# A change to a kernel

A Trainium2 kernel in raw Bass. Each change is traced through the code before it is run; then its result is given, and at the end why.

## The inputs

From the reference program:

~~~python
kernel_name = 'mk_decoder_preln_d1_seqx_r8_7b2801'
~~~

The reference program's inputs, by name, type and shape:

~~~text
x: float32 [128, 64, 128]
ctx_1024: float32 [128, 64, 128]
L0_attn_Wq: float32 [128, 128]
L0_attn_Wk: float32 [8, 128]
L0_attn_Wv: float32 [8, 128]
L0_xattn_Wi0: float32 [512, 256]
L0_xattn_Wh0: float32 [512, 128]
L0_xattn_bi0: float32 [512]
L0_xattn_bh0: float32 [512]
L0_xattn_Wi1: float32 [512, 128]
L0_xattn_Wh1: float32 [512, 128]
L0_xattn_bi1: float32 [512]
L0_xattn_bh1: float32 [512]
L0_xattn_Wq: float32 [128, 128]
L0_xattn_Wo: float32 [128, 256]
L0_xattn_bo: float32 [128]
L0_ffn_router_W: float32 [128, 8]
L0_ffn_router_b: float32 [8]
L0_ffn_W1: float32 [8, 128, 512]
L0_ffn_b1: float32 [8, 512]
L0_ffn_W2: float32 [8, 512, 128]
L0_ffn_b2: float32 [8, 128]
~~~

## The kernel

This version passes the check below. Parts that the changes do not touch are left out, as marked.

~~~python
from contextlib import ExitStack
import concourse.bass as bass
from concourse import mybir
F32 = mybir.dt.float32
F16 = mybir.dt.float16
BF16 = mybir.dt.bfloat16
I32 = mybir.dt.int32
U32 = mybir.dt.uint32
ALU = mybir.AluOpType
ACT = mybir.ActivationFunctionType
AX = mybir.AxisListType
P = 128
B, T, D = 128, 64, 128
NPAIR = B // 2
NH, DK = 16, 8
HG = 4
EPS = 1e-5
GB = B // 2
GP = GB // 2
NE, FF = 8, 512
FC = FF // P
WIDE = 512 // GP
PAD = (WIDE - 4) // 2
NSPLIT = 24
S = 4096.0
NT = B * T // P + NE
WX0, WA0, WH0, WI1, WH1 = 0, 4, 8, 12, 16
def wait(eng, semaphore, value):
    if not (isinstance(value, int) and value <= 0):
        eng.wait_ge(semaphore, value)
def decoder_kernel(nc, x, ctxT, wqT, wkT, wvT, wi0T, wh0T, bi0, bh0, wi1T, wh1T, bi1, bh1,
                   xwq, woT, bo, rw, rb, w1, b1, w2, b2, out):
    x1_dram = nc.dram_tensor("x1_scratch", [B, T, D], F32, kind="Internal").ap()
    xs_dram = nc.dram_tensor("sorted_x", [NT * P, D], F32, kind="Internal").ap()
    ys_dram = nc.dram_tensor("sorted_y", [NT * P, D], F32, kind="Internal").ap()
    with ExitStack() as persist:
        block_sems = []
        def sem(name):
            block_sems.append(nc.alloc_semaphore(name=name))
            return block_sems[-1]
        def clear_semaphores():
            nc.clear_and_free_semaphores(block_sems)
            nc.all_engine_barrier()
            block_sems.clear()
        def sbp(name, shape, dt=F32):
            return persist.enter_context(nc.sbuf_tensor(name, shape, dt))
        ident = sbp("ident", [P, P])
        ones = sbp("ones", [P, P])
        pm = sbp("pm", [P, 2])
        X = sbp("X", [P, NPAIR * D])
        Xp = X[:, :].rearrange("p (n d) -> p n d", d=D)
        XA = X[:, :].rearrange("p (t b) -> p t b", b=B)
        s_const = sem("s_const")
        recurrence_ctx = ExitStack()
        def sbr(name, shape, dt=F32):
            return recurrence_ctx.enter_context(nc.sbuf_tensor(name, shape, dt))
        KH = sbr("KH", [P, 2, B * T], F16)
        VH = sbr("VH", [P, 2, NPAIR, D], F16)
        XT = sbr("XT", [P, 2, T, B], F16)
        WL = sbr("WL", [P, 20, 2, P], F16)
        WO2 = sbr("WO2", [P, 2, P], F16)
        BL = sbr("BL", [P, 2, 4 * P], BF16)
        onesb = sbr("onesb", [P, GB], BF16)
        II = sbr("II", [P, 64])
# ... lines 65 to 69 left out
        wq_sb = sbr("wq_sb", [P, P])
        wk_sb = sbr("wk_sb", [P, DK])
        wv_sb = sbr("wv_sb", [P, DK])
        S0, S1, SK, SV, I0, I1, IK, IV = range(8)
        with ExitStack() as c1:
            def sb(name, shape, dt=F32):
                return c1.enter_context(nc.sbuf_tensor(name, shape, dt))
            def ps(name, shape, dt=F32):
                return c1.enter_context(nc.psum_tensor(name, shape, dt))
            CT = XT[:, :, :, :].rearrange("p a t b -> p (a t b)").bitcast(F32)
# ... lines 80 to 116 left out
            with nc.Block() as block:
                @block.sync
                def _(sync):
                    sync.dma_start(CT, ctxT).then_inc(s_ctx, 16)
                    sync.dma_start(xwq_sb[:, :], xwq).then_inc(s_wo, 16)
                    sync.dma_start(wo_sb[:, :, :], woT.rearrange("(a p) n -> p a n", a=2)).then_inc(s_wo, 16)
                    sync.dma_start(wq_sb[:, :], wqT).then_inc(s_wo, 16)
                    sync.dma_start(wk_sb[:, :], wkT).then_inc(s_wo, 16)
                    sync.dma_start(wv_sb[:, :], wvT).then_inc(s_wo, 16)
                    sync.dma_start(bo_sb[:, :], bo.rearrange("(p a) -> p a", a=1)).then_inc(s_wo, 16)
                    sync.dma_start(Xp, x.rearrange("(n two) t d -> (two t) n d", two=2)).then_inc(s_x, 16)
                    sync.wait_ge(s_x, 16)
# ... lines 129 to 155 left out
                def _(pool):
                    pool.memset(bb[:, :, :], 0.0).then_inc(s_bz, 1)
                    pool.memset(ident[:, :], 0.0).then_inc(s_const, 1)
                    pool.memset(ones[:, :], 1.0).then_inc(s_const, 1)
                    pool.memset(II[:, :], 0.0).then_inc(s_const, 1)
                    pool.memset(rowm[:, :], 0.0).then_inc(s_const, 1)
                    pool.memset(onesb[:, :], 1.0).then_inc(s_const, 1)
                    pool.wait_ge(s_const, 5)
                    pool.affine_select(out=ident[:, :], in_=ident[:, :], compare_op=ALU.not_equal, fill=1.0,
                                       base=0, pattern=[[-1, P]], channel_multiplier=1).then_inc(s_const, 1)
                    pool.affine_select(out=II[:, :], in_=II[:, :], compare_op=ALU.not_equal, fill=1.0,
# ... lines 167 to 173 left out
                def _(pe):
                    pe.wait_ge(s_const, 9)
                    pe.wait_ge(v_mx, 8)
                    nc.tensor.transpose(psS[0:8, 0:P], mx[:, :], ident[:, :]).then_inc(p_sc, 1)
                    pe.wait_ge(v_sc, 2)
                    nc.tensor.matmul(psS[:, 128:136], ones[0:8, :], dg[:, :], start=True, stop=True).then_inc(p_sc, 1)
# ... lines 180 to 193 left out
                def _(dve):
                    dve.wait_ge(s_w, 64)
                    nc.vector.tensor_reduce(mx[:, 0:1], wl32[:, 0:12 * P], AX.X, ALU.max,
                                            apply_absolute_value=True).then_inc(v_mx, 1)
                    nc.vector.tensor_reduce(mx[:, 1:2], wl32[:, 12 * P:], AX.X, ALU.max,
                                            apply_absolute_value=True).then_inc(v_mx, 1)
                    dve.wait_ge(s_wo, 96)
                    nc.vector.tensor_reduce(mx[:, 2:3], xwq_sb[:, :], AX.X, ALU.max,
                                            apply_absolute_value=True).then_inc(v_mx, 1)
                    nc.vector.tensor_reduce(mx[:, 3:4], wo_sb[:, :, :], AX.XY, ALU.max,
                                            apply_absolute_value=True).then_inc(v_mx, 1)
                    for k, w in enumerate((wq_sb, wk_sb, wv_sb)):
                        nc.vector.tensor_reduce(mx[:, 5 + k:6 + k], w[:, :], AX.X, ALU.max,
                                                apply_absolute_value=True).then_inc(v_mx, 1)
                    dve.wait_ge(s_ctx, 16)
                    nc.vector.tensor_reduce(mx[:, 4:5], CT, AX.X, ALU.max,
                                            apply_absolute_value=True).then_inc(v_mx, 1)
                    dve.wait_ge(p_sc, 1)
                    nc.vector.tensor_reduce(mxr[:, :], psS[0:8, 0:P], AX.X, ALU.max).then_inc(v_sc, 1)
                    dve.wait_ge(v_sc, 1)
                    nc.vector.tensor_scalar(dg[:, :], ident[0:8, 0:8], mxr[:, 0:1], None, ALU.mult).then_inc(v_sc, 1)
                    dve.wait_ge(p_sc, 2)
                    n = 2
                    def step(ins):
                        nonlocal n
                        n += 1
                        ins.then_inc(v_sc, 1)
                        dve.wait_ge(v_sc, n)
                    step(nc.vector.tensor_scalar(gm[:, :], psS[:, 128:136], 1e-12, 1e12, ALU.max, ALU.min))
                    step(nc.vector.tensor_scalar(pw[:, :].bitcast(I32), gm[:, :].bitcast(I32), 0x7F800000, None,
                                                 ALU.bitwise_and))
                    step(nc.vector.tensor_scalar(tmp[:, 0:2], pw[:, 0:2], 2.0 ** -13, None, ALU.mult))
                    step(nc.vector.scalar_tensor_tensor(tmp[:, 2:3], pw[:, 4:5], 2.0 ** -6, pw[:, 2:3],
                                                        ALU.mult, ALU.mult))
                    step(nc.vector.tensor_scalar(tmp[:, 4:5], pw[:, 4:5], 2.0 ** -8, 2.0 ** -6, ALU.max, ALU.mult))
                    step(nc.vector.tensor_tensor(tmp[:, 3:4], tmp[:, 4:5], pw[:, 3:4], ALU.mult))
                    step(nc.vector.reciprocal(sc[:, 0:4], tmp[:, 0:4]))
# ... lines 231 to 233 left out
                    dve.wait_ge(s_const, 9)
                    nc.vector.tensor_reduce(pm[:, :], ident[:, :].rearrange("p (h k) -> p h k", h=2), AX.X,
                                            ALU.add).then_inc(v_pm, 1)
                    dve.wait_ge(v_pm, 1)
                    nc.vector.tensor_scalar(
                        smask[:, :].rearrange("p (n h k) -> p n h k", h=2, k=2),
                        pm[:, :].unsqueeze(1).unsqueeze(3).broadcast_to([P, GP, 2, 2]),
                        sc[:, IK:IK + 1], None, ALU.mult).then_inc(v_b, 1)
                    nc.vector.tensor_reduce(par[:, 0:1], ident[0:64, 0:64:2], AX.X, ALU.add).then_inc(v_b, 1)
                    nc.vector.tensor_reduce(par[:, 1:2], ident[0:64, 1:64:2], AX.X, ALU.add).then_inc(v_b, 1)
                    dve.wait_ge(v_b, 3)
                    nc.vector.tensor_scalar(pmask[:, :, :], par[:, :].unsqueeze(2).broadcast_to([64, 2, 64]),
# ... lines 246 to 249 left out
                    def step2(ins):
                        nonlocal n2
                        n2 += 1
                        ins.then_inc(v_b, 1)
                        dve.wait_ge(v_b, n2)
# ... lines 255 to 286 left out
        with ExitStack() as c2:
            def sb(name, shape, dt=F32):
                return c2.enter_context(nc.sbuf_tensor(name, shape, dt))
            def ps(name, shape, dt=F32):
                return c2.enter_context(nc.psum_tensor(name, shape, dt))
            QA = 4
            DOWN = 2.0 ** -18
            wrep = sb("wrep", [P, QA + 1, HG, 4, DK])
            wst = sb("wst", [P, 2, QA + 1, P], F16)
            wvs = sb("wvs", [P, 2, DK], F16)
            m4 = sb("m4", [P, 4])
            lo = sb("lo", [P, 2])
            s2 = sb("s2", [P, 8])
            pmv = sb("pmv", [P, 2])
            ob = sb("ob", [P, 2, 2, DK])
            st6 = sb("st6", [P, NPAIR, 6])
            mv = sb("mv", [P, NPAIR, 2])
# ... lines 304 to 309 left out
            QS = sb("QS", [P, 2, 512], F16)
            KS = sb("KS", [P, 2, P], F16)
            VB = sb("VB", [P, 2, 2, 2, DK])
            pmx = sb("pmx", [P, 2, NH])
            pr = sb("pr", [P, 2, NH, 64])
            prT = sb("prT", [P, 8, P])
            pv = sb("pv", [P, 512])
            rden = sb("rden", [P, NH])
            yv = sb("yv", [P, NH, DK])
            psSc = ps("psSc", [P, 4, 512])
            psQ = ps("psQ", [P, 512])
            psK = ps("psK", [P, 512])
            psT = ps("psT", [P, 2, 512])
            v_c = sem("v_c")
            v_s2 = sem("v_s2")
            a_w2 = sem("a_w2")
            v_w2 = sem("v_w2")
            v_st = sem("v_st")
            a_sd = sem("a_sd")
            v_rs = sem("v_rs")
            v_xn = sem("v_xn")
            p_xt = sem("p_xt")
            a_xh = sem("a_xh")
            v_xl = sem("v_xl")
            p_q = sem("p_q")
            a_hq = sem("a_hq")
            v_qs = sem("v_qs")
            v_vb = sem("v_vb")
            p_s = sem("p_s")
            v_m = sem("v_m")
            v_sub = sem("v_sub")
            a_ex = sem("a_ex")
            p_pt = sem("p_pt")
            a_pt = sem("a_pt")
            p_o = sem("p_o")
            a_o = sem("a_o")
            p_ot = sem("p_ot")
            v_rd = sem("v_rd")
            v_y = sem("v_y")
            v_x1 = sem("v_x1")
            def has(n):
                return not isinstance(n, int) or 0 <= n < NPAIR
            def run_steps(eng, step):
                for i in range(-3, 2):
                    step(i, i % 2)
                with eng.Fori(2, NPAIR - 5, 2) as i:
                    step(i, 0)
                    step(i + 1, 1)
                for i in range(NPAIR - 4, NPAIR + 1):
                    step(i, i % 2)
            with nc.Block() as block:
                @block.tensor
                def _(pe):
                    pe.wait_ge(v_c, 5)
                    pe.wait_ge(v_w2, QA + 2)
                    def split3(out, w, x, first=0):
                        for k, (a, b) in enumerate(((0, 0), (1, 0), (0, 1))):
                            mm = nc.tensor.matmul(out, w(a), x(b), start=(k == 0), stop=(k == 2))
                        return mm
                    def scores(n, u):
                        for a in range(QA):
                            for b in range(2):
                                for g in range(4):
                                    mm = nc.tensor.matmul(
                                        psSc[64 * b:64 * b + 64, g, 64 * a:64 * a + 64],
                                        QS[32 * g:32 * g + 32, u, a * P + 64 * b:a * P + 64 * b + 64],
                                        KS[32 * g:32 * g + 32, u, 64 * b:64 * b + 64],
                                        start=True, stop=True)
                        return mm
                    def step(i, u):
                        if has(i + 2):
                            n = i + 2
                            pe.wait_ge(v_xn, n + 1)
                            wait(pe, v_qs, n)
                            wait(pe, v_vb, n - 1)
                            nc.tensor.transpose(psK[:, 0:P], xn[:, u, :], ident[:, :]).then_inc(p_xt, 1)
                        if has(i + 1):
                            n = i + 1
                            pe.wait_ge(v_qs, n + 1)
                            wait(pe, v_sub, n)
                            scores(n, 1 - u).then_inc(p_s, 1)
                        if has(i - 1):
                            n = i - 1
                            pe.wait_ge(a_o, n + 1)
                            for k in range(4):
                                mm = nc.tensor.transpose(psT[:, 1, k * P:(k + 1) * P], pv[:, k * P:(k + 1) * P], ident[:, :])
                            mm.then_inc(p_ot, 1)
                        if has(i):
                            pe.wait_ge(a_ex, i + 1)
                            for hp in range(8):
                                if hp == 4:
                                    wait(pe, v_y, 2 * i)
                                mm = nc.tensor.transpose(psT[:, hp // 4, (hp % 4) * P:(hp % 4 + 1) * P],
                                                         pr[:, u, 2 * hp:2 * hp + 2, :].rearrange("p h k -> p (h k)"),
                                                         ident[:, :])
                                if hp % 4 == 3:
                                    mm.then_inc(p_pt, 1)
                        if has(i + 2):
                            n = i + 2
                            pe.wait_ge(a_xh, n + 1)
                            pe.wait_ge(v_xl, n + 1)
                            for a in range(QA):
                                split3(psQ[:, a * P:(a + 1) * P], lambda k: wst[:, k, a, :], lambda k: xh[:, u, k, :])
                            mm = split3(psK[:, P:2 * P], lambda k: wst[:, k, QA, :], lambda k: xh[:, u, k, :])
                        if has(i + 1):
                            for b in range(2):
                                for h in range(2):
                                    mm = split3(psK[64 * h:64 * h + 64, 2 * P + DK * b:2 * P + DK * (b + 1)],
                                                lambda k: xh[:, 1 - u, k, 64 * b:64 * b + 64], lambda k: wvs[:, k, :])
                        if has(i + 2) or has(i + 1):
                            mm.then_inc(p_q, 1)
                        if has(i):
                            pe.wait_ge(v_vb, i + 1)
                            for half in range(2):
                                pe.wait_ge(a_pt, 2 * i + half + 1)
                                for w, c0 in ((VB[:, u, :, :, :], 0), (ob[:, :, :, :], 256)):
                                    for j in range(4):
                                        mm = nc.tensor.matmul(psT[32 * j:32 * j + 32, 0, c0 + half * P:c0 + (half + 1) * P],
                                                              w.rearrange("p a b d -> p (a b d)"), prT[:, 4 * half + j, :],
                                                              start=True, stop=True)
                            mm.then_inc(p_o, 1)
                    run_steps(pe, step)
                @block.scalar
                def _(act):
                    act.wait_ge(v_st, 2 * NPAIR + 1)
                    nc.scalar.activation(sd[:, :], sd[:, :], ACT.Sqrt).then_inc(a_sd, 1)
                    act.wait_ge(v_s2, 6)
                    act.wait_ge(v_c, 5)
                    for a in range(QA + 1):
                        nc.scalar.activation(wst[:, 0, a, :], wrep[:, a, :, :, :].rearrange("p g r d -> p (g r d)"), ACT.Copy,
                                             scale=s2[:, a // QA:a // QA + 1]).then_inc(a_w2, 1)
                    nc.scalar.activation(wvs[:, 0, :], wv_sb[:, :], ACT.Copy, scale=s2[:, 2:3]).then_inc(a_w2, 1)
                    def step(i, u):
                        if has(i - 1):
                            n = i - 1
                            act.wait_ge(p_o, n + 1)
                            wait(act, p_ot, n)
                            nc.scalar.activation(pv[:, :], psT[:, 0, :], ACT.Copy).then_inc(a_o, 1)
                        if has(i + 2):
                            n = i + 2
                            act.wait_ge(p_xt, n + 1)
                            nc.scalar.activation(xh[:, u, 0, :], psK[:, 0:P], ACT.Copy, scale=S).then_inc(a_xh, 1)
                        if has(i):
                            wait(act, p_o, i)
                            for k in range(2):
                                act.wait_ge(p_pt, 2 * i + k + 1)
                                nc.scalar.activation(prT[:, 4 * k:4 * k + 4, :].rearrange("p n t -> p (n t)"),
                                                     psT[:, k, :], ACT.Copy).then_inc(a_pt, 1)
                        if has(i + 2):
                            n = i + 2
                            act.wait_ge(p_q, n + 1)
                            wait(act, v_qs, n)
                            nc.scalar.activation(hq[:, :], psQ[:, :], ACT.Copy, scale=lo[:, 0:1]).then_inc(a_hq, 1)
                            nc.scalar.activation(hk[:, :], psK[:, P:2 * P], ACT.Copy, scale=lo[:, 1:2]).then_inc(a_hq, 1)
                        if has(i + 1):
                            act.wait_ge(v_sub, i + 2)
                            pn = pr[:, 1 - u, :, :].rearrange("p h k -> p (h k)")
                            nc.scalar.activation(pn, pn, ACT.Exp, scale=s2[:, 3:4]).then_inc(a_ex, 1)
                    run_steps(act, step)
                @block.vector
                def _(dve):
                    nc.vector.tensor_copy(
                        wrep[:, 0:QA, :, :, :].rearrange("p a g r d -> p (a g) r d"),
                        wq_sb[:, :].rearrange("p (h d) -> p h d", d=DK).unsqueeze(2).broadcast_to([P, NH, 4, DK])).then_inc(v_c, 1)
                    nc.vector.tensor_copy(
                        wrep[:, QA, :, :, :].rearrange("p g r d -> p (g r) d"),
                        wk_sb[:, :].unsqueeze(1).broadcast_to([P, 16, DK])).then_inc(v_c, 1)
                    nc.vector.tensor_reduce(m4[:, :], ident[:, :].rearrange("p (g r d) -> p r g d", g=4, r=4),
                                            AX.XY, ALU.add).then_inc(v_c, 1)
                    for b in range(2):
                        nc.vector.tensor_copy(ob[:, b, :, :], pm[:, :].unsqueeze(2).broadcast_to([P, 2, DK])).then_inc(v_c, 1)
                    dve.wait_ge(v_c, 5)
                    nc.vector.tensor_scalar(s2[:, 5:8], pw[:, 5:8], 2.0 ** -13, None, ALU.mult).then_inc(v_s2, 1)
                    dve.wait_ge(v_s2, 1)
                    nc.vector.reciprocal(s2[:, 0:3], s2[:, 5:8]).then_inc(v_s2, 1)
                    nc.vector.scalar_tensor_tensor(s2[:, 3:4], pw[:, 5:6], 2.0 ** -14 * DK ** -0.5, pw[:, 6:7],
                                                   ALU.mult, ALU.mult).then_inc(v_s2, 1)
                    nc.vector.tensor_scalar(s2[:, 4:5], pw[:, 7:8], 2.0 ** -13 / S, None, ALU.mult).then_inc(v_s2, 1)
                    dve.wait_ge(v_s2, 4)
                    nc.vector.tensor_scalar(pmv[:, :], pm[:, :], s2[:, 4:5], None, ALU.mult).then_inc(v_s2, 1)
                    nc.vector.tensor_tensor(lo[:, 0:1], m4[:, 2:3], m4[:, 3:4], ALU.add).then_inc(v_c, 1)
                    nc.vector.tensor_tensor(lo[:, 1:2], m4[:, 1:2], m4[:, 3:4], ALU.add).then_inc(v_c, 1)
                    dve.wait_ge(v_c, 7)
                    nc.vector.tensor_scalar(lo[:, :], lo[:, :], DOWN, None, ALU.mult).then_inc(v_s2, 1)
                    for n in range(NPAIR):
                        nc.vector.bn_stats(st6[:, n, :], Xp[:, n, :]).then_inc(v_st, 1)
                    for n in range(NPAIR):
                        dve.wait_ge(v_st, n + 1)
                        nc.vector.bn_aggr(mv[:, n, :], st6[:, n, :]).then_inc(v_st, 1)
                    dve.wait_ge(v_st, 2 * NPAIR)
                    nc.vector.tensor_scalar(sd[:, :], mv[:, :, 1], EPS, None, ALU.add).then_inc(v_st, 1)
                    for a in range(QA + 1):
                        dve.wait_ge(a_w2, a + 1)
                        nc.vector.scalar_tensor_tensor(wst[:, 1, a, :], wrep[:, a, :, :, :].rearrange("p g r d -> p (g r d)"),
                                                       s2[:, a // QA:a // QA + 1], wst[:, 0, a, :],
                                                       ALU.mult, ALU.subtract).then_inc(v_w2, 1)
                    dve.wait_ge(a_w2, QA + 2)
                    nc.vector.scalar_tensor_tensor(wvs[:, 1, :], wv_sb[:, :], s2[:, 2:3], wvs[:, 0, :],
                                                   ALU.mult, ALU.subtract).then_inc(v_w2, 1)
                    dve.wait_ge(a_sd, 1)
                    nc.vector.reciprocal(rs[:, :], sd[:, :]).then_inc(v_rs, 1)
                    dve.wait_ge(v_rs, 1)
                    dve.wait_ge(v_s2, 6)
                    mvf = mv[:, :, :].rearrange("p n k -> p (n k)")
                    def step(i, u):
                        if has(i + 2):
                            n = i + 2
                            dve.wait_ge(a_xh, n + 1)
                            nc.vector.scalar_tensor_tensor(xh[:, u, 1, :], psK[:, 0:P], S, xh[:, u, 0, :],
                                                           ALU.mult, ALU.subtract).then_inc(v_xl, 1)
                        if has(i + 3):
                            n = i + 3
                            wait(dve, p_xt, n - 1)
                            nc.vector.tensor_scalar(xn[:, 1 - u, :], X[:, bass.ds(n * D, D)], mvf[:, bass.ds(n * 2, 1)],
                                                    rs[:, bass.ds(n, 1)], ALU.subtract, ALU.mult).then_inc(v_xn, 1)
                        if has(i - 1):
                            n = i - 1
                            dve.wait_ge(p_ot, n + 1)
                            for b in range(2):
                                q = slice(64 * b, 64 * b + 64)
                                nc.vector.reciprocal(
                                    rden[q, :].rearrange("p (k h) -> p k h", h=2),
                                    psT[q, 1, 256:512].rearrange("p (k b h d) -> p k b h d", b=2, h=2, d=DK)[:, :, b, :, 0]
                                ).then_inc(v_rd, 1)
                            dve.wait_ge(v_rd, 2 * n + 2)
                            for b in range(2):
                                q = slice(64 * b, 64 * b + 64)
                                nc.vector.tensor_tensor(
                                    yv[q, :, :].rearrange("p (k h) d -> p k h d", h=2),
                                    psT[q, 1, 0:256].rearrange("p (k b h d) -> p k b h d", b=2, h=2, d=DK)[:, :, b, :, :],
                                    rden[q, :].rearrange("p (k h) -> p k h", h=2).unsqueeze(3).broadcast_to([64, 8, 2, DK]),
                                    ALU.mult).then_inc(v_y, 1)
                        if has(i + 1):
                            n = i + 1
                            dve.wait_ge(p_s, n + 1)
                            sv = psSc[:, :, 0:256].rearrange("p g (a k) -> p g a k", a=QA)
                            mxv = pmx[:, 1 - u, :].rearrange("p (g a) -> p g a", g=4)
                            nc.vector.tensor_reduce(mxv, sv, AX.X, ALU.max).then_inc(v_m, 1)
                        if has(i + 1):
                            n = i + 1
                            dve.wait_ge(v_m, n + 1)
                            wait(dve, p_pt, 2 * (n - 1))
                            nc.vector.tensor_tensor(pr[:, 1 - u, :, :].rearrange("p (g a) k -> p g a k", g=4), sv,
                                                    mxv.unsqueeze(3).broadcast_to([P, 4, QA, 64]),
                                                    ALU.subtract).then_inc(v_sub, 1)
                        if has(i - 1):
                            n = i - 1
                            dve.wait_ge(v_y, 2 * n + 2)
                            xrow = X[:, bass.ds(n * D, D)].rearrange("p (a g d) -> p a g d", a=QA, g=4)
                            nc.vector.tensor_tensor(xrow, xrow, yv[:, :, :].rearrange("p (g a) d -> p a g d", g=4),
                                                    ALU.add).then_inc(v_x1, 1)
                        if has(i + 2):
                            n = i + 2
                            dve.wait_ge(a_hq, 2 * n + 2)
                            nc.vector.scalar_tensor_tensor(KS[:, u, :], psK[:, P:2 * P], DOWN, hk[:, :],
                                                           ALU.mult, ALU.subtract)
                            nc.vector.scalar_tensor_tensor(QS[:, u, :], psQ[:, :], DOWN, hq[:, :],
                                                           ALU.mult, ALU.subtract).then_inc(v_qs, 1)
                        if has(i + 1):
                            n = i + 1
                            dve.wait_ge(p_q, n + 2)
                            wait(dve, p_o, n - 1)
                            nc.vector.tensor_tensor(
                                VB[:, 1 - u, :, :, :],
                                psK[:, 256:272].rearrange("p (b d) -> p b d", b=2).unsqueeze(2).broadcast_to([P, 2, 2, DK]),
                                pmv[:, :].unsqueeze(1).unsqueeze(3).broadcast_to([P, 2, 2, DK]),
                                ALU.mult).then_inc(v_vb, 1)
                    run_steps(dve, step)
        clear_semaphores()
        with ExitStack() as c3:
            def sb(name, shape, dt=F32):
                return c3.enter_context(nc.sbuf_tensor(name, shape, dt))
            st6 = sb("st6b", [P, NPAIR, 6])
            mv = sb("mvb", [P, NPAIR, 2])
            sd = sb("sdb", [P, NPAIR])
            rs = sb("rsb", [P, NPAIR])
            xn = sb("xnb", [P, 8, D])
            psX = c3.enter_context(nc.psum_tensor("psX", [P, 2, 512], F32))
            s_x1 = sem("s_x1")
            v_st = sem("v_st3")
            a_sd = sem("a_sd3")
            v_rs = sem("v_rs3")
            v_xn = sem("v_xn3")
            p_xt = sem("p_xt3")
            a_xt = sem("a_xt3")
            v_xt = sem("v_xt3")
            v_st3z = sem("v_st3z")
            NC4 = NPAIR // 4
            with nc.Block() as block:
                @block.sync
                def _(sync):
                    sync.dma_start(x1_dram.rearrange("(n two) t d -> (two t) n d", two=2), Xp).then_inc(s_x1, 16)
                    sync.wait_ge(s_x1, 16)
                @block.tensor
                def _(pe):
                    for c in range(NC4):
                        if c >= 2:
                            pe.wait_ge(v_xt, c - 1)
                        for n in range(4):
                            pe.wait_ge(v_xn, 4 * c + n + 1)
                            mm = nc.tensor.transpose(psX[:, c % 2, n * P:(n + 1) * P], xn[:, (4 * c + n) % 8, :], ident[:, :])
                        mm.then_inc(p_xt, 1)
                def parts(part, c):
                    return XT[:, part, :, 8 * c:8 * c + 8].rearrange("p t b -> p b t")
                @block.scalar
                def _(act):
                    act.wait_ge(v_st3z, 1)
                    nc.scalar.activation(sd[:, :], sd[:, :], ACT.Sqrt).then_inc(a_sd, 1)
                    for c in range(NC4):
                        act.wait_ge(p_xt, c + 1)
                        nc.scalar.activation(parts(0, c), psX[:, c % 2, :].rearrange("p (b t) -> p b t", t=T),
                                             ACT.Copy, scale=S).then_inc(a_xt, 1)
                @block.vector
# ... lines 623 to 647 left out
        with ExitStack() as c4:
            def sb(name, shape, dt=F32):
                return c4.enter_context(nc.sbuf_tensor(name, shape, dt))
            class Group:
                pass
            G = []
            for g in range(2):
# ... lines 655 to 675 left out
                ps = lambda n: c4.enter_context(nc.psum_tensor(f"{n}_{t}", [P, 512], F32))
# ... lines 677 to 711 left out
            def run_halves(half, eng):
                half(G[0], None, 0, None)
                half(G[1], G[0], 0, 0)
                half(G[0], G[1], 1, 0)
                with eng.Fori(1, T - 1) as t:
                    half(G[1], G[0], t, t)
                    half(G[0], G[1], t + 1, t)
                half(G[1], G[0], T - 1, T - 1)
                half(None, G[1], None, T - 1)
            with nc.Block() as block:
                @block.sync
                def _(sync):
                    sync.wait_ge(v_zt, 1)
                    for k in range(NT // 8):
                        sync.dma_start(xs_dram[k * 8 * P:(k + 1) * 8 * P, :].rearrange("(p j) d -> p (j d)", j=8),
                                       zt[:, :]).then_inc(d_z, 16)
                    sync.wait_ge(d_z, 16 * (NT // 8))
                @block.tensor
                def _(pe):
                    pe.wait_ge(s_zero, 18)
                    def gates(q, layer, blk, mov, parts=((0, 0), (1, 0), (0, 1))):
                        for j in range(4):
                            for w, m in parts:
                                mm = nc.tensor.matmul(q.z[layer][:, j * GB:(j + 1) * GB], WL[:, blk + j, w, :],
                                                      mov[m], start=False, stop=False, skip_group_check=True)
                        return mm
                    def gates_as_ready(q, layer, blk, mov, ready, t):
                        wait(pe, ready, 2 * t - 1)
                        gates(q, layer, blk, mov, ((0, 0), (1, 0)))
                        wait(pe, ready, 2 * t)
                        return gates(q, layer, blk, mov, ((0, 1),))
                    def bias(q, layer):
                        for j in range(4):
                            nc.tensor.matmul(q.z[layer][:, j * GB:(j + 1) * GB], BL[:, layer, j * P:(j + 1) * P],
                                             onesb[:, :], start=(j == 0), stop=False, skip_group_check=True)
                    def early0h(q):
                        bias(q, 0)
                        gates(q, 0, WH0, [q.h[0][:, 0:GB, k] for k in range(2)])
                    def early0x(q, t):
                        pe.wait_ge(q.s_xs, t + 1)
                        gates(q, 0, WX0, [q.xs[:, k, :] for k in range(2)]).then_inc(q.s_xu, 1)
                    def early1(q):
                        bias(q, 1)
                        gates(q, 1, WH1, [q.h[1][:, 0:GB, k] for k in range(2)])
                    def half(L, A, lt, at):
                        last = isinstance(at, int) and at == T - 1
                        def scores(n0, n1):
                            for n in range(n0, n1):
                                pair = A.g * GP + n
                                for k in range(2):
                                    mm = nc.tensor.matmul(A.S[:, WIDE * n:WIDE * (n + 1)],
                                                          KH[:, k, pair * P:(pair + 1) * P],
                                                          A.h[1][:, 2 * n:2 * n + WIDE // 2, :].rearrange("p b k -> p (b k)"),
                                                          start=(k == 0), stop=(k == 1))
                            return mm
# ... lines 767 to 785 left out
                        if A:
                            pe.wait_ge(A.s_pe, at + 1)
                            nc.tensor.transpose(A.S[:, 128:256], A.pe[:, :], ident[:, :]).then_inc(A.s_pt, 1)
                            if not last:
                                early0x(A, at + 1)
# ... lines 791 to 809 left out
                def _(act):
                    def half(L, A, lt, at):
                        def gate_tanh(l):
                            act.wait_ge(L.s_z[l], lt + 1)
                            nc.scalar.activation(L.gt[l][:, :, :].rearrange("p g b -> p (g b)"), L.z[l][:, 0:4 * GB],
                                                 ACT.Tanh, scale=sc[:, I0 + l:I0 + l + 1]).then_inc(L.s_tg[l], 1)
                        def out_gate(l):
                            act.wait_ge(L.s_tg[l], lt + 1)
                            nc.scalar.activation(L.os[l][:, :], L.gt[l][:, 3, :], ACT.Copy, scale=S / 2,
                                                 bias=S / 2).then_inc(L.s_os[l], 1)
                        def cell_tanh(l):
                            act.wait_ge(L.s_c[l], lt + 1)
                            nc.scalar.activation(L.tc[l][:, :], L.c[l][:, :], ACT.Tanh, scale=0.5).then_inc(L.s_tc[l], 1)
# ... lines 823 to 834 left out
                        if A:
                            act.wait_ge(A.s_ar, at + 1)
                            wait(act, A.s_ao, at)
                            nc.scalar.activation(A.a32[:, :], A.ar[:, :], ACT.Tanh, bias=bo_sb[:, 0:1],
                                                 scale=sc[:, IV:IV + 1]).then_inc(A.s_ta, 1)
# ... lines 840 to 854 left out
                    def half(L, A, lt, at):
                        if L:
                            if not (isinstance(lt, int) and lt == T - 1):
                                pool.wait_ge(L.s_xu, lt + 1)
                                pool.tensor_copy(L.xs[:, :, :], XTn(L, lt + 1)).then_inc(L.s_xs, 1)
                        if A:
                            pool.wait_ge(A.s_ta, at + 1)
                            pool.tensor_copy(X[:, bass.ds(at * B + A.g * GB, GB)], A.a32[:, :]).then_inc(A.s_ao, 1)
                    def XTn(L, t):
                        return XTf[:, :, bass.ds(t * B + L.g * GB, GB)]
# ... lines 865 to 876 left out
                def _(dve):
                    dve.wait_ge(s_zero, 18)
                    def half(L, A, lt, at):
                        def cell(l):
                            dve.wait_ge(L.s_tg[l], lt + 1)
                            nc.vector.scalar_tensor_tensor(L.u[l][:, 0, :], L.gt[l][:, 1, :], 1.0, L.c[l][:, :],
                                                           ALU.add, ALU.mult).then_inc(L.s_uv[l], 1)
                            nc.vector.scalar_tensor_tensor(L.u[l][:, 1, :], L.gt[l][:, 0, :], 1.0, L.gt[l][:, 2, :],
                                                           ALU.add, ALU.mult).then_inc(L.s_uv[l], 1)
                            dve.wait_ge(L.s_uv[l], 2 * lt + 2)
                            nc.vector.scalar_tensor_tensor(L.c[l][:, :], L.u[l][:, 0, :], 0.5, L.u[l][:, 1, :],
                                                           ALU.mult, ALU.add).then_inc(L.s_c[l], 1)
                        def hidden(l):
                            dve.wait_ge(L.s_tc[l], lt + 1)
                            dve.wait_ge(L.s_os[l], lt + 1)
                            nc.vector.tensor_tensor(L.h[l][:, 0:GB, 0], L.os[l][:, :], L.tc[l][:, :],
                                                    ALU.mult).then_inc(L.s_h[l], 1)
                            nc.vector.tensor_tensor(L.h32[l][:, :], L.os[l][:, :], L.tc[l][:, :],
                                                    ALU.mult).then_inc(L.s_h32[l], 1)
                        def hidden_low(l):
                            dve.wait_ge(L.s_h32[l], lt + 1)
                            dve.wait_ge(L.s_h[l], 2 * lt + 1)
                            nc.vector.tensor_tensor(L.h[l][:, 0:GB, 1], L.h32[l][:, :], L.h[l][:, 0:GB, 0],
                                                    ALU.subtract).then_inc(L.s_h[l], 1)
# ... lines 901 to 906 left out
                        if A:
                            dve.wait_ge(A.s_st, at + 1)
                            nc.vector.tensor_reduce(A.nm[:, :], A.S[0:64, 0:64], AX.X, ALU.max,
                                                    negate=True).then_inc(A.s_nm, 1)
                        if L:
# ... lines 912 to 933 left out
                        if A:
                            dve.wait_ge(A.s_mx, at + 1)
                            nc.vector.tensor_reduce(A.ar[:, :].rearrange("p (n b) -> p n b", b=2), A.Mv,
                                                    AX.X, ALU.add).then_inc(A.s_ar, 1)
                        if A:
                            dve.wait_ge(A.s_ta, at + 1)
# ... lines 940 to 946 left out
        with ExitStack() as c5:
            def sb(name, shape, dt=F32):
                return c5.enter_context(nc.sbuf_tensor(name, shape, dt))
            def ps(name, shape, dt=F32):
                return c5.enter_context(nc.psum_tensor(name, shape, dt))
            X2 = sb("X2", [P, T, D])
            XN = X[:, :].rearrange("p (t d) -> p t d", d=D)
# ... lines 954 to 1027 left out
            NCH = T // 4
            x_rows = xs_dram.rearrange("(j p) d -> p j d", p=P)
            y_rows = ys_dram.rearrange("(j p) d -> p j d", p=P)
            with nc.Block() as block:
                @block.sync
                def _(sync):
# ... lines 1034 to 1041 left out
                    def load(j, u):
                        wait(sync, p_xt, j - 1)
                        sync.dma_start(xg[:, u, :], x_rows[:, bass.ds(j, 1), :].rearrange("p j d -> p (j d)")).then_inc(d_xg[u], 16)
                    def store(j, u):
                        sync.wait_ge(v_ys, j + 1)
                        sync.dma_start(y_rows[:, bass.ds(j, 1), :].rearrange("p j d -> p (j d)"), ys[:, u, :]).then_inc(d_ys[u], 16)
# ... lines 1048 to 1050 left out
                    def two(j):
                        load(j + 2, 0)
                        store(j, 0)
                        load(j + 3, 1)
                        store(j + 1, 1)
# ... lines 1056 to 1081 left out
                def _(pe):
                    for c in range(NCH):
                        if c >= 2:
                            pe.wait_ge(v_x2, c - 1)
                        for n in range(4):
                            mm = nc.tensor.transpose(psX[:, c % 2, n * P:(n + 1) * P], XA[:, 4 * c + n, :], ident[:, :])
                        mm.then_inc(p_a, 1)
                    pe.wait_ge(s_wf, 96)
                    def logits(c):
                        pe.wait_ge(a_t, c + 1)
                        for n in range(4):
                            t = 4 * c + n
                            mm = nc.tensor.matmul(psL[:, t * NE:(t + 1) * NE], xT[:, c % 2, n * P:(n + 1) * P], rw_sb[:, :],
                                                  start=True, stop=True)
                        mm.then_inc(p_l, 1)
                    pe.wait_ge(v_x2, NCH)
                    for c in range(NCH):
                        if c >= 2:
                            pe.wait_ge(a_t, c - 1)
                        for n in range(4):
                            pe.wait_ge(v_xn, 4 * c + n + 1)
                            mm = nc.tensor.transpose(psX[:, c % 2, n * P:(n + 1) * P], XN[:, 4 * c + n, :], ident[:, :])
                        mm.then_inc(p_t, 1)
                        if c >= 1:
# ... lines 1106 to 1112 left out
                    def turn(j, u):
                        pe.wait_ge(d_xg[u], 8 * (j - u) + 16)
                        wait(pe, a_xt, j - 1)
                        nc.tensor.transpose(psX[:, u, 0:P], xg[:, u, :], ident[:, :]).then_inc(p_xt, 1)
                    def hidden(j, u):
                        col = pe.value_load(etab[0:1, 0, bass.ds(j, 1)], min_val=0, max_val=(NE - 1) * FF)
                        pe.wait_ge(a_xt, j + 1)
                        wait(pe, v_hb, j - 1)
                        nc.tensor.matmul(psH[:, u, :], xgT[:, u, :], w1_sb[:, bass.ds(col, FF)],
                                         start=True, stop=True).then_inc(p_h, 1)
                    def turn_hidden(j, u):
                        pe.wait_ge(v_hb, j + 1)
                        wait(pe, a_ht, j - 1)
                        for c in range(FC):
                            mm = nc.tensor.transpose(psHT[:, u, c * P:(c + 1) * P], hb[:, u, c * P:(c + 1) * P], ident[:, :])
                        mm.then_inc(p_ht, 1)
                    def output(j, u):
                        col = pe.value_load(etab[0:1, 0, bass.ds(j, 1)], min_val=0, max_val=(NE - 1) * FF)
                        pe.wait_ge(a_ht, j + 1)
                        wait(pe, v_ys, j - 1)
                        for c in range(FC):
                            mm = nc.tensor.matmul(psY[:, u, 0:P], hT[:, u, c, :], w2_sb[:, bass.ds(col + c * P, P)],
                                                  start=(c == 0), stop=(c == FC - 1))
                        mm.then_inc(p_y, 1)
# ... lines 1137 to 1139 left out
                    def step(j, u):
                        turn(j + 1, 1 - u)
                        turn_hidden(j, u)
                        hidden(j + 1, 1 - u)
                        output(j, u)
# ... lines 1145 to 1153 left out
                def _(act):
# ... lines 1155 to 1163 left out
                    def turned(j, u):
                        act.wait_ge(p_xt, j + 1)
                        wait(act, p_h, j - 1)
                        nc.scalar.activation(xgT[:, u, :], psX[:, u, 0:P], ACT.Copy).then_inc(a_xt, 1)
                    def relu(j, u):
                        act.wait_ge(p_ht, j + 1)
                        wait(act, p_y, j - 1)
                        nc.scalar.activation(hT[:, u, :, :].rearrange("p c n -> p (c n)"), psHT[:, u, :],
                                             ACT.Relu).then_inc(a_ht, 1)
                    turned(0, 0)
                    def step(j, u):
                        turned(j + 1, 1 - u)
                        relu(j, u)
# ... lines 1177 to 1184 left out
                def _(dve):
# ... lines 1186 to 1211 left out
                    def step(ins):
                        nonlocal k
                        k += 1
                        ins.then_inc(v_r, 1)
                        dve.wait_ge(v_r, k)
# ... lines 1217 to 1219 left out
                    step(nc.vector.tensor_tensor(lg[:, :, :], psL.rearrange("p (t e) -> p t e", e=NE),
                                                 rbb[:, :].unsqueeze(1).broadcast_to(full), ALU.add))
                    step(nc.vector.tensor_reduce(m1[:, :], lg[:, :, :], AX.X, ALU.max))
                    nc.vector.tensor_tensor(eg[:, :, :], lg[:, :, :], m1[:, :].unsqueeze(2).broadcast_to(full),
                                            ALU.subtract).then_inc(v_sub, 2)
                    step(nc.vector.tensor_tensor(one[:, :, :], lg[:, :, :], m1[:, :].unsqueeze(2).broadcast_to(full), ALU.is_equal))
                    step(nc.vector.tensor_tensor(one[:, :, :], one[:, :, :], wgt[:, :].unsqueeze(1).broadcast_to(full), ALU.mult))
                    step(nc.vector.tensor_reduce(m1[:, :], one[:, :, :], AX.X, ALU.max))
                    nc.vector.tensor_tensor(one[:, :, :], one[:, :, :], m1[:, :].unsqueeze(2).broadcast_to(full),
                                            ALU.is_equal).then_inc(v_one, 1)
# ... lines 1230 to 1246 left out
                    step(nc.vector.tensor_tensor(tot[:, :, :], tot[:, :, :], one[:, :, :], ALU.mult))
                    step(nc.vector.tensor_reduce(slotf[:, :], tot[:, :, :], AX.X, ALU.add))
                    nc.vector.tensor_copy(slot[:, :], slotf[:, :]).then_inc(v_slot, 1)
                    step(nc.vector.tensor_tensor_scan(tex[:, :], ones[:, 0:NT], tilestart[:, :], -float(P), ALU.mult, ALU.add))
                    step(nc.vector.tensor_tensor(past[:, :, :], tex[:, :].unsqueeze(2).broadcast_to([P, NT, NE]),
                                                 end[:, :].unsqueeze(1).broadcast_to([P, NT, NE]), ALU.is_ge))
                    step(nc.vector.tensor_reduce(tex[:, :], past[:, :, :], AX.X, ALU.add))
                    step(nc.vector.tensor_scalar(tex[:, :], tex[:, :], float(NE - 1), None, ALU.min))
                    step(nc.vector.tensor_scalar(etab[:, 0, :], tex[:, :], float(FF), None, ALU.mult))
                    nc.vector.tensor_scalar(etab[:, 1, :], tex[:, :], float(D), None, ALU.mult).then_inc(v_slot, 1)
                    dve.wait_ge(a_eg, 1)
                    step(nc.vector.tensor_reduce(m1[:, :], eg[:, :, :], AX.X, ALU.add))
                    nc.vector.reciprocal(gate[:, :], m1[:, :]).then_inc(v_sub, 1)
                    dve.wait_ge(v_slot, 2)
                    def add_b1(j, u):
                        col = dve.value_load(etab[0:1, 0, bass.ds(j, 1)], min_val=0, max_val=(NE - 1) * FF)
                        dve.wait_ge(p_h, j + 1)
                        wait(dve, p_ht, j - 1)
                        nc.vector.tensor_tensor(hb[:, u, :], psH[:, u, :], b1_sb[:, bass.ds(col, FF)], ALU.add).then_inc(v_hb, 1)
                    def add_b2(j, u):
                        col = dve.value_load(etab[0:1, 1, bass.ds(j, 1)], min_val=0, max_val=(NE - 1) * D)
                        dve.wait_ge(p_y, j + 1)
                        wait(dve, d_ys[u], 8 * (j - u))
                        nc.vector.tensor_tensor(ys[:, u, :], psY[:, u, 0:P], b2_sb[:, bass.ds(col, D)], ALU.add).then_inc(v_ys, 1)
                    add_b1(0, 0)
                    def step2(j, u):
                        add_b1(j + 1, 1 - u)
                        add_b2(j, u)
# ... lines 1275 to 1287 left out
def kernel(**inputs):
# ... lines 1289 to 1309 left out
    for name, a in arrays.items():
        a = c(a)
        feed[f"in_{name}"] = a
        aps[name] = nc.dram_tensor(f"in_{name}", a.shape, mybir.dt.from_np(a.dtype), kind="ExternalInput").ap()
    o = nc.dram_tensor("out_0", [B, T, D], F32, kind="ExternalOutput").ap()
# ... lines 1315 to 1318 left out
~~~

## The check

Each version is built for the chip and then run in the instruction-level simulator with its race detector on. The run must end, and the outputs must be finite and agree with the reference within bounds. A version can fail by a data race, a semaphore race, a deadlock, NaN or inf, wrong values, a read of memory that it has not written, or a refusal by the build. The simulator fills memory that was never written with NaN and refuses most reads of bytes that still belong to an earlier tile. The race detector takes semaphore waits and drains, with what follows from them, as order. Queue order serves between TensorE's matmuls and transposes, except in the row-tile case below; on another engine it does not order a compute instruction's write after an earlier compute instruction's read, whatever the distance. It also counts as data races, when nothing orders them, two engines on one PSUM bank and 32-partition quadrant, reads included; two matmuls from different row tiles of one tiling mode into one bank and quadrant; and two Pool instructions in which different Q7 cores both read or both write the same 16 partitions, the cores being counted from each operand's start partition. A wait on an engine's compute instruction covers its earlier compute instructions. Most reads of SBUF or PSUM bytes last written under another tensor's name are refused, padding included.

## Change 1, to the kernel above

~~~diff
--- before.py
+++ after.py
@@ -391,14 +391,14 @@
                         if has(i - 1):
                             n = i - 1
                             pe.wait_ge(a_o, n + 1)
+                            wait(pe, v_y, 2 * n)
                             for k in range(4):
-                                mm = nc.tensor.transpose(psT[:, 1, k * P:(k + 1) * P], pv[:, k * P:(k + 1) * P], ident[:, :])
+                                c0 = 256 + k % 2 * P
+                                mm = nc.tensor.transpose(psSc[:, k // 2, c0:c0 + P], pv[:, k * P:(k + 1) * P], ident[:, :])
                             mm.then_inc(p_ot, 1)
                         if has(i):
                             pe.wait_ge(a_ex, i + 1)
                             for hp in range(8):
-                                if hp == 4:
-                                    wait(pe, v_y, 2 * i)
                                 mm = nc.tensor.transpose(psT[:, hp // 4, (hp % 4) * P:(hp % 4 + 1) * P],
                                                          pr[:, u, 2 * hp:2 * hp + 2, :].rearrange("p h k -> p (h k)"),
                                                          ident[:, :])
@@ -412,6 +412,7 @@
                                 split3(psQ[:, a * P:(a + 1) * P], lambda k: wst[:, k, a, :], lambda k: xh[:, u, k, :])
                             mm = split3(psK[:, P:2 * P], lambda k: wst[:, k, QA, :], lambda k: xh[:, u, k, :])
                         if has(i + 1):
+                            wait(pe, v_vb, i + 1)
                             for b in range(2):
                                 for h in range(2):
                                     mm = split3(psK[64 * h:64 * h + 64, 2 * P + DK * b:2 * P + DK * (b + 1)],
@@ -522,6 +523,14 @@
                             wait(dve, p_xt, n - 1)
                             nc.vector.tensor_scalar(xn[:, 1 - u, :], X[:, bass.ds(n * D, D)], mvf[:, bass.ds(n * 2, 1)],
                                                     rs[:, bass.ds(n, 1)], ALU.subtract, ALU.mult).then_inc(v_xn, 1)
+                        if has(i + 1):
+                            n = i + 1
+                            dve.wait_ge(p_s, n + 1)
+                            if has(i - 1):
+                                dve.wait_ge(p_ot, i)
+                            sv = psSc[:, :, 0:256].rearrange("p g (a k) -> p g a k", a=QA)
+                            mxv = pmx[:, 1 - u, :].rearrange("p (g a) -> p g a", g=4)
+                            nc.vector.tensor_reduce(mxv, sv, AX.X, ALU.max).then_inc(v_m, 1)
                         if has(i - 1):
                             n = i - 1
                             dve.wait_ge(p_ot, n + 1)
@@ -529,22 +538,16 @@
                                 q = slice(64 * b, 64 * b + 64)
                                 nc.vector.reciprocal(
                                     rden[q, :].rearrange("p (k h) -> p k h", h=2),
-                                    psT[q, 1, 256:512].rearrange("p (k b h d) -> p k b h d", b=2, h=2, d=DK)[:, :, b, :, 0]
+                                    psSc[q, 1, 256:512].rearrange("p (k b h d) -> p k b h d", b=2, h=2, d=DK)[:, :, b, :, 0]
                                 ).then_inc(v_rd, 1)
                             dve.wait_ge(v_rd, 2 * n + 2)
                             for b in range(2):
                                 q = slice(64 * b, 64 * b + 64)
                                 nc.vector.tensor_tensor(
                                     yv[q, :, :].rearrange("p (k h) d -> p k h d", h=2),
-                                    psT[q, 1, 0:256].rearrange("p (k b h d) -> p k b h d", b=2, h=2, d=DK)[:, :, b, :, :],
+                                    psSc[q, 0, 256:512].rearrange("p (k b h d) -> p k b h d", b=2, h=2, d=DK)[:, :, b, :, :],
                                     rden[q, :].rearrange("p (k h) -> p k h", h=2).unsqueeze(3).broadcast_to([64, 8, 2, DK]),
                                     ALU.mult).then_inc(v_y, 1)
-                        if has(i + 1):
-                            n = i + 1
-                            dve.wait_ge(p_s, n + 1)
-                            sv = psSc[:, :, 0:256].rearrange("p g (a k) -> p g a k", a=QA)
-                            mxv = pmx[:, 1 - u, :].rearrange("p (g a) -> p g a", g=4)
-                            nc.vector.tensor_reduce(mxv, sv, AX.X, ALU.max).then_inc(v_m, 1)
                         if has(i + 1):
                             n = i + 1
                             dve.wait_ge(v_m, n + 1)
~~~

### Trace

1. The diff, hunk by hunk.
- PE, pv transposes: the target moves from `psT[:, 1, ...]` to `psSc[:, k // 2, 256 + k % 2 * P ...]`, banks 0 and 1, columns 256:512. `wait(pe, v_y, 2 * n)` is added before them, and the `v_y` wait at `hp == 4` goes.
- PE, V matmuls into psK: `wait(pe, v_vb, i + 1)` is added.
- DVE: the score max moves ahead of the reciprocal block and gains `dve.wait_ge(p_ot, i)` when `has(i - 1)`.
- DVE: reciprocal reads `psSc[q, 1, 256:512]`, the yv multiply reads `psSc[q, 0, 256:512]`. The old max block is removed; the subtract stays after yv.

2. Do the columns match? k=0 gives bank 0, c0=256; k=1 bank 0, 384; k=2 bank 1, 256; k=3 bank 1, 384. Thus pv columns 0:256 land in bank 0 and 256:512 in bank 1. In pv, `VB` fills c0=0 and `ob` fills 256, so numerators are in bank 0 and denominators in bank 1, as the two reads take them. Scores use columns 0:256 (64·a+64 ≤ 256). No overlap, no access past the 512-column bank, and psSc is not enlarged.

3. Can PE transposes meet a DVE read of psSc in banks 0 and 1? DVE step i now reads psSc in the max, reciprocals, yv multiplies and subtract, in that order. The max waits `p_s >= i+2` and `p_ot >= i`, so both PE writes of step i are complete. Trip i=1: PE does scores(2), then transposes of pair 0 (p_ot=1); DVE waits p_s 3 and p_ot 1. Trip i=30: p_s 32, p_ot 30. At i=-1 and 0 there is no pv transpose, and the guard skips the wait. All reads of a step follow both writes.

4. Can the next PE write overtake the reads? In step i+1, scores(i+2) come first and wait `v_sub` i+2, the subtract of DVE step i. A wait on that covers the earlier max, reciprocals and multiplies. The transposes follow in the queue. That holds while `has(i + 1)` is true in the PE step, up to i=62.

5. At PE step 63 there are no scores. Transposes of pair 62 wait `a_o >= 63` and `v_y >= 124`. In DVE step 62, `v_y` 124 comes from pair 61, before the subtract of pair 63, which still reads banks 0 and 1. Does v_y alone leave that subtract racing? Yes, by itself. But `a_o` 63 is the pv copy in ACT step 63, behind ACT step 62's `act.wait_ge(v_sub, i + 2)` = 64. That wait precedes it on ACT's queue, so a_o 63 implies v_sub 64, the subtract of pair 63. The race is closed through ACT.
PE step 64: transposes of pair 63 wait a_o 64 and v_y 126; the latter is pair 62's multiply in DVE step 63. No other psSc reader remains.

6. Scores come from 32-row tiles (`QS[32 * g:...]`, one g per bank) and the new transposes use all 128 rows. Does a score still in flight in bank 0 or 1 collide with a transpose? The Trainium skill's PSUM page states the collision for different row tiles of one tiling mode; the full array is another mode, and matmuls start and complete in program order. The columns are disjoint too. The reverse order is separated by `v_sub`. Every score is `start=True, stop=True`, and the same page says clearing written bits leaves data, so the transpose does not damage scores in the same bank. This is the least certain point, but the stated condition is not met.

7. What did the removed `v_y` wait protect? First, psT bank 1. Its remaining writers are pr transposes hp 4 to 7, and its reader is ACT's k=1 copy. PE in step i-1 already waited `a_pt` up to 2(i-1)+2, so the bank is free. Bank 0 is written by hp 0 to 3 after `a_o >= i` at the top. ACT's pv copy reads bank 0 only. Closed.

8. Second, V matmuls into psK at i=62, where the `has(i + 2)` block and its v_vb wait are absent. The old v_y 124 implied DVE had passed step 61's VB read. The new wait asks `v_vb >= 63`, VB of pair 62 in DVE step 61, and covers the earlier KS read. That KS read waited `a_hq`, so ACT's hk read is covered too. At i ≤ 61 the value equals the v_vb wait already at the step's top (n-1 = i+1). At i=-1 it is 0 and is skipped. Closed by the added line.

9. DVE buffers touched by the reorder.
- pmx: does the max overwrite a slot still read by an earlier subtract? p_s i+2 means scores(i+1) waited v_sub i+1, which covers the subtract of step i-2 on that slot.
- rden: reciprocals of step i overwrite what the multiplies of step i-1 read; DVE waited `v_y` 2n+2 before X's add in step i-1.
- yv: multiplies overwrite what X's add read in step i-1; the wait on `v_rd` 2n+2 covers earlier DVE instructions, that add included.
- pr: the subtract still waits `v_m` and p_pt 2i. `sv` and `mxv` are bound in the earlier `has(i + 1)` branch of the same call.

10. Deadlock? PE step i needs a_o i, which needs ACT past v_sub i+1, from DVE step i-1. DVE step i-1 needs p_s i+1 and p_ot i-1, both from PE step i-1, ahead of the pr transposes there. Its tail needs a_hq (p_q i+2) and its VB needs p_q i+2, from PE step i-1. PE step i-1's V matmuls wait v_vb i, from DVE step i-2. In DVE step i, xl needs a_xh i+3, reached in ACT step i after a_o i, and ACT there needs p_o i and p_ot i-1, from PE step i-1. Each edge points backwards, or upwards within a step. First trip i=-2: only the x transposes, QKV matmuls and their copies run. Last, i=64: transposes, then reciprocals on p_ot 64. No cycle.

11. Legality: the transposes are fp32 in and out, within one bank; DVE's multiply has one PSUM tensor and one SBUF tensor; waits on loop expressions match forms already used, such as `wait(pe, v_y, 2 * i)`.

12. No fault was found. The riskiest access is the pair-62 transpose at PE step 63 against the subtract of pair 63, closed by `pe.wait_ge(a_o, n + 1)` through ACT's `act.wait_ge(v_sub, i + 2)`. What remains is the mix of 32-row and full-array writes in a bank, which the stated rule allows. The forecast is a pass.

Verdict before the run: it passes the check (chance of passing: 86 in 100).

### Result

The version passed the check.

## Why change 1 passed

A near version failed with a data race:

~~~text
PsumBankConflict: PSUM bank conflict (core 0): PE WRITE(psK) and the earlier DVE READ(psK) both use PSUM bank 5, partitions 0-31, and nothing orders them: the earlier instruction is DVE instruction #1001 and engine PE is only synchronized with DVE instructions through #1000.
Prior Instruction I-1995 : DVE TensorTensor wait:S[p_o]>=61 out=[dt.float32@VB_set:[[64, 128], [1, 32]]] in=[dt.float32@psK_set+256:[[512, 128], [8, 2], [0, 2], [1, 8]], dt.float32@pmv_set:[[2, 128], [0, 2], [1, 2], [0, 8]]] op=AluOpType.mult  update:S[v_vb]++1
[cut]
~~~

From that version to this one:

~~~diff
--- before.py
+++ after.py
@@ -413,4 +413,5 @@
                             mm = split3(psK[:, P:2 * P], lambda k: wst[:, k, QA, :], lambda k: xh[:, u, k, :])
                         if has(i + 1):
+                            wait(pe, v_vb, i + 1)
                             for b in range(2):
                                 for h in range(2):
~~~

The change removes `wait(pe, v_y, 2 * i)` at `hp == 4`. That wait guarded more than psT. At PE step i=62 the `has(i + 2)` block, with its `wait(pe, v_vb, n - 1)`, is gone, yet the V matmuls still write psK for pair 63. In the kernel before the change `v_y` 124, pair 61's multiply in DVE step 62, lay after DVE step 61's VB read of psK and so covered it. The moved wait, `2 * n` with n=61, asks only 122: pair 60's multiply in DVE step 61, before that read.

The near version lacks `wait(pe, v_vb, i + 1)`. Its message names the read: the DVE TensorTensor into VB with `wait:S[p_o]>=61`, so n=62, against a PE write to psK in bank 5. PE is synchronized through #1000 while the read is #1001. #1000 is likely the QS operation just before VB, reached through `v_qs` 64.

The added line asks `v_vb` 63, which is that VB operation's increment. The deciding rule, from the check and the PSUM skill page, is that two engines may not use one bank and quadrant unordered.

For the new psSc use, `dve.wait_ge(p_ot, i)` orders reads after the transposes. `v_sub` orders the next writes, in PE step 63 through ACT's `a_o`; in step 64 the moved wait, `v_y` 126, orders them.

The trace in hindsight. Step 8 decided it: i=62, the missing block, the old 124 and the new 63 all recount correctly, and the near run confirms that exact access. Step 5's ACT chain also holds: `a_o` 63 follows `v_sub` 64.

Step 10 is false in "First trip i=-2: only the x transposes, QKV matmuls": `run_steps` starts at -3, where DVE already makes xn for pair 0, and at -2 PE runs the Q and K matmuls but no V matmuls, since `has(i + 1)` fails until -1. The cycle argument survives.

Step 6 inferred that 32-row scores and full-array transposes may share a bank in queue order. The pass shows the checker accepts this; it settles nothing about the chip.

To carry over. When a wait is moved or removed in a software-pipelined loop, list every buffer it covered on that queue and recount the last trips, where a conditional block that carries another wait may no longer run.
